# A change to a kernel

A Trainium2 kernel in raw Bass. Each change is traced through the code before it is run; then its result is given, and at the end why.

## The kernel

This version passes the check below. Parts that the changes do not touch are left out, as marked.

~~~python
import numpy as np
import concourse.bass as bass
from concourse import mybir
from contextlib import ExitStack
B, S_IN, F_IN = 64, 375, 16
PATCH, STRIDE, D = 16, 8, 64
T = (S_IN - PATCH) // STRIDE + 1
NH, NKV, HD = 8, 4, 8
E, HID = 8, 128
NR = 16
NL = 2
C = 4
PP = B // 2 // C
W = PP * T
LEVELS = (2, 4, 8, 16)
GT = 120
GROUPS_OF_TOKENS = W // GT
RT = 2 * GROUPS_OF_TOKENS
DECAY = -0.6065306597126334
SS_SCALE = 2.0 ** 20
NEG = -1.0e30
GROUPS = [
# ... lines 23 to 31 left out
COL, GROUP_OF, N_CONST = {}, {}, 0
GROUP_RANGE = []
# ... lines 34 to 39 left out
    GROUP_RANGE.append((_start, N_CONST))
VECS = ["tok_b", "gamma", "beta", "b_w", "b_a", "k_k", "k_a", "r_k", "gn_w", "gn_b", "bi", "bo",
        "eps_ln", "eps_gn", "zero", "ten_ln2", "mix0", "mix1", "mix2", "mix3", "mix4", "mix5", "eidx", "shared",
        "cw_mid", "cw_low", "rb_mid", "rb_low", "feat0", "feat1", "tok0", "tok1", "tok", "early0", "early1"]
H_, N_ = 0, W
def slot(i):
    return i * W
ATT_, Q_, KX_, PB_ = W, 5 * W, 6 * W, 14 * W
VD_ = PB_ + 1024
PT_ = VD_ + PP * 2 * NKV * 18
XT_ = PT_ + 1024
CH = T + 1
PH, HW = PP // 2, W // 2
CW_PARTS = ((0, 0, GT), (2, 0, GT), (1, 0, HW - GT), (1, HW - GT, GT))
HG = NH // 2
UNITS = PP // 2
HA = 4
M4_, L_, TT_, U_, Y_ = slot(11), slot(9), slot(3), slot(19), slot(3)
KR_ = slot(1)
X_, VT_, LT_, TB_, SA_ = ((slot(5), slot(7)), (slot(1), slot(17)), (slot(10), slot(15)),
                               (slot(5), slot(7)), (slot(5), slot(19)))
WG1_ = slot(19) + PP * D
ARENA = WG1_ + 2 * PP * 128
CW_ = slot(13) + 160
G_ = (slot(6), slot(17))
SEMS = """rb_steps r_steps g_steps cst0 cst1 cst2 cst3 cst4 cst_bf ids psum0 init oneka rb_split
r_id r_oh wsI wsum
tok_mm tok_y h0 ln_xc ln_sq ln_var ln_log ln_rs ln_out
q_mm q_mul q_sum k_mm k_mul k_sum kx_lo kx v_mm vd s_mm s_max s_sub s_exp pt_mm pt_ev pv_mm o_rec att
attT_mm attT wo_mm h1
gate_mm g_sub g_exp cw cwT_mm c_hi c_r c_mid cwT b2_mm b2_add
hid_mm gelu y_mm cwb_mm cwb y_mul acc
delta xi xa xi_late rk_mm rk vw_mm vw aw_mm aw_aa aw_sg ab_mm ab g_hid g_sig gg_mm gg cs ep em kk0 kk_sq kk_mm kk_cl kk_ln kk_rs
kk bt0 bt tk kp kt kr1 krr krb bon0 bon_mm bon vt_mm vt vd_hi
m_mm m_ev lv1 tt1 ltb ttb lt32 sab x_mm x_ev t_mm t_ev u_mm u_ev y_mm2 y_ev z_mm z_ev w_mm sa o_mm o_ev
gn_a bonb gn_g ro_mm h3 f_mm f_relu r_mm r_relu fo_mm fo out_done""".split()
LNS = ["lt", "l1", "l2", "l3", "gn", "l4"]
SEMS += [f"x{c}" for c in range(C)] + [f"wg{l}_{c}" for l in range(NL) for c in range(C)]
LAG = 2
def schedule():
    order = []
    def stage(*steps):
        for name, i in steps:
            order.extend((name, i, c) for c in range(C))
    def norm(k):
        stage(("mean", k), ("var", k))
# ... lines 86 to 129 left out
ORDER = schedule()
COUNT = {}
for _name, _i, _c in ORDER:
    COUNT[_name, _i, _c] = 1 + sum(1 for key in COUNT if key[0] == _name)
def audio_tower(nc, xT, consts, masks_bf, route, wr, out):
    fp32, bf16, i32 = mybir.dt.float32, mybir.dt.bfloat16, mybir.dt.int32
    ALU, ACT, AX = mybir.AluOpType, mybir.ActivationFunctionType, mybir.AxisListType
    ctx = ExitStack()
    with ctx:
        def sb(name, shape, dt):
            return ctx.enter_context(nc.sbuf_tensor(name, shape, dt))
        sem = {n: ctx.enter_context(nc.semaphore(n)) for n in SEMS}
        K = sb("K", [128, N_CONST], fp32)
        KB = sb("KB", [128, 128 + T + E * 128], bf16)
# ... lines 144 to 149 left out
        rb_split = sb("rb_split", [3 * (NR + 1), 2, NL * 128], bf16)
        smax = sb("smax", [128, C, 2 * NH], fp32)
        orec = sb("orec", [128, C, 2 * NH], fp32)
        oneka = sb("oneka", [128, 1], fp32)
        PS = ctx.enter_context(nc.psum_tensor("PS", [128, 2 * C, 512], fp32))
        def k(name, lo=0, hi=None, p0=0, p1=128):
            o, w = COL[name]
            return K[p0:p1, o + lo:o + (w if hi is None else hi)]
        def vec(name):
            o = COL["vecs"][0] + VECS.index(name)
            return K[:, o:o + 1]
        def a(c, off, n=W, p0=0, p1=128):
            return arena[p0:p1, c, off:off + n]
        def pair(ap, t=T):
            return ap.rearrange("q (p t) -> q p t", t=t)
        def bank(c, b, n=W, lo=0, p0=0, p1=128):
            return PS[p0:p1, 2 * c + b, lo:lo + n]
        def twin(c, lo=0):
            return PS[:, 2 * c:2 * c + 2, lo:lo + HW]
        def both(c, n=W):
            return PS[:, 2 * c:2 * c + 2, 0:n]
        def over_pairs(ap, n=PP):
            return ap.unsqueeze(1).broadcast_to([ap.shape[0], n, ap.shape[1]])
        def half(c, off, j, lo, n, rows=T):
            return arena[64 * j:64 * j + rows, c, off + lo:off + lo + n]
        def halves(ap):
            return ap.rearrange("q (b w) -> q b w", b=2)
        def to_bank(c, b, n, j, i, rows):
            return PS[64 * j:64 * j + rows, 2 * c + b, n * i:n * i + n]
        def kr(c):
            return a(c, KR_, 2 * W).rearrange("q (p u t) -> q p u t", u=2, t=T)
        def m2(c):
            return a(c, M4_, 4 * W).rearrange("q (p u t) -> q p u t", u=4, t=T)[:, :, 2, :]
        def values_of(c, hh):
            vd = a(c, VD_, PP * 2 * NKV * 18, 64 * hh, 64 * hh + 64).rearrange("q (x u) -> q x u", u=18)
            source = bank(c, 0, 512, 0, 64 * hh, 64 * hh + 64).rearrange("q (x d) -> q x d", d=HD)
            return vd[:, :, 9 * hh:9 * hh + HD], vd[:, :, 9 * hh + HD], source
        def gate(r, n=C * RT * E):
            return a(0, slot(14) + C * RT * E * r, n)
        def part_bf(c, i):
            return a(c, slot(i), W // 2).bitcast(bf16)
        rtmp = a(0, ARENA - 4 * B, 4 * B, 0, 1).rearrange("q (r b) -> q r b", b=B)
        identb, maskb, selb = KB[:, 0:128], KB[:, 128:128 + T], KB[:, 128 + T:]
        LN_EXP = "natural_log_exp_and_others"
        NORM_SLOTS = {p: (slot(2), slot(3)) for p in LNS}
        NORM_SLOTS["gn"] = (slot(10), slot(17))
        block = ctx.enter_context(nc.Block())
        @block.sync
        def _(sp):
            def load_consts(g):
                lo, hi = GROUP_RANGE[g]
                sp.dma_start(K[:, lo:hi], consts[:, lo:hi]).then_inc(sem[f"cst{g}"], 16)
            load_consts(0)
            for c in range(C):
                sp.dma_start(a(c, XT_, 2 * PP * CH), xT[:, c, :]).then_inc(sem[f"x{c}"], 16)
            sp.dma_start(rid[:], route[0:1, :]).then_inc(sem["ids"], 16)
            sp.dma_start(ridb[:], route[0:1, :].broadcast_to([3 * (NR + 1), B])).then_inc(sem["ids"], 16)
            load_consts(1)
            sp.dma_start(KB[:], masks_bf).then_inc(sem["cst_bf"], 16)
            for g in (4, 2, 3):
                load_consts(g)
# ... lines 211 to 220 left out
                            dst = WG0[:, 2 * PP * c + n, :] if l == 0 else a(c, WG1_ + 128 * n, 128)
                            sp.dma_start(dst, wr[:, bass.ds(e * 128 + l * (NR + 1) * 128, 128)]).then_inc(
                                sem[f"wg{l}_{c}"], 16)
            for c in range(C):
                sp.wait_ge(sem["fo"], c + 1)
                sp.dma_start(out[:, c * W:(c + 1) * W], a(c, slot(6))).then_inc(sem["out_done"], 16)
            sp.wait_ge(sem["out_done"], 16 * C)
        @block.gpsimd
        def _(pool):
            g = nc.gpsimd
            for c in range(C):
                g.memset(a(c, PB_, 1024), 1.0)
                g.memset(a(c, VD_, PP * 2 * NKV * 18), 0.0).then_inc(sem["init"], 1)
            def shared_plus_identity():
                pool.wait_ge(sem["cst4"], 16)
                pool.wait_ge(sem["cst1"], 16)
                for l in range(NL):
                    ws = k("Ws", 128 * l, 128 * l + 128)
                    g.tensor_tensor(ws, ws, k("identf"), ALU.add).then_inc(sem["wsI"], 1)
            def add_shared(l, c):
                pool.wait_ge(sem["wsI"], l + 1)
                pool.wait_ge(sem[f"wg{l}_{c}"], 16 * 2 * PP)
                w = WG0[:, 2 * PP * c:2 * PP * (c + 1), :] if l == 0 else a(c, WG1_, 2 * PP * 128).rearrange(
                    "q (b n) -> q b n", n=128)
                shared = k("Ws", 128 * l, 128 * l + 128).unsqueeze(1).broadcast_to([128, 2 * PP, 128])
                g.tensor_tensor(w, w, shared, ALU.add).then_inc(sem["wsum"], 1)
            for name, i, c in ORDER:
                n = COUNT[name, i, c]
                if name == "q":
                    pool.wait_ge(sem["q_mul"], n)
                    g.tensor_tensor(a(c, Q_), a(c, Q_), a(c, slot(3)), ALU.add).then_inc(sem["q_sum"], 1)
                elif name == "k":
                    pool.wait_ge(sem["k_mul"], n)
                    g.tensor_tensor(a(c, slot(4)), a(c, slot(4)), a(c, PT_), ALU.add).then_inc(sem["k_sum"], 1)
                elif name == "s":
                    pool.wait_ge(sem["k_sum"], COUNT["k", 0, c])
                    g.tensor_tensor(a(c, KX_ + 2 * i * W, 2 * W).rearrange("q (p h t) -> q p h t", p=2, t=T)[:, :, HA:NH],
                                    pair(a(c, slot(4) + 2 * i * T, 2 * T)).unsqueeze(2).broadcast_to([128, 2, NH - HA, T]),
# ... lines 259 to 264 left out
                elif name == "y":
                    pool.wait_ge(sem["y_mul"], n)
                    if i:
                        pool.wait_ge(sem["acc"], COUNT["y", i - 1, c])
                    g.tensor_tensor(a(c, H_), a(c, H_), a(c, slot(3 + i % 2)), ALU.add).then_inc(sem["acc"], 1)
                elif name == "mixes":
                    pool.wait_ge(sem["xa"], n)
                    for u in (4, 5):
                        last = g.tensor_tensor(a(c, slot(3 + u)), a(c, slot(3 + u)), a(c, N_), ALU.add)
                    last.then_inc(sem["xi_late"], 1)
                elif name == "kb":
                    pool.wait_ge(sem["kk"], n)
                    g.tensor_tensor(a(c, slot(5)), a(c, slot(3)), a(c, slot(15)), ALU.mult).then_inc(sem["bt0"], 1)
                    pool.wait_ge(sem["bt0"], n)
                    g.tensor_tensor(a(c, slot(5)), a(c, slot(5)), a(c, slot(14)), ALU.mult).then_inc(sem["bt"], 1)
                elif name == "m":
                    pool.wait_ge(sem["m_ev"], n)
                    p0, p1 = i * PP // 2, (i + 1) * PP // 2
                    tt = a(c, TT_, 2 * W).rearrange("q (p u t) -> q p u t", u=2, t=T)[:, p0:p1]
                    m4 = a(c, M4_, 4 * W).rearrange("q (p u t) -> q p u t", u=4, t=T)[:, p0:p1]
                    g.tensor_tensor(tt[:, :, 0, :], pair(a(c, L_))[:, p0:p1], over_pairs(k("negm1"), PP // 2), ALU.mult)
                    g.tensor_tensor(tt[:, :, 1, :], m4[:, :, 2, :], over_pairs(k("negm1T"), PP // 2),
                                    ALU.mult).then_inc(sem["lv1"], 1)
                    pool.wait_ge(sem["lv1"], n)
                    tt2 = a(c, TT_ + 2 * p0 * T, W).rearrange("q (p t) -> q p t", t=2 * T)
                    g.tensor_tensor(tt2, tt2, over_pairs(k("eye2"), PP // 2), ALU.add).then_inc(sem["tt1"], 1)
                elif name == "lx" and i == 0:
                    add_shared(1, c)
                elif name == "var" and LNS[i] == "gn":
                    pool.wait_ge(sem["gn_a"], c + 1)
                    g.tensor_tensor(a(c, slot(10)), a(c, slot(10)), a(c, slot(16)), ALU.mult).then_inc(sem["gn_g"], 1)
        @block.scalar
        def _(act):
            s = nc.scalar
            loaded = [None]
            def tables(name):
                if loaded[0] != name:
                    s.preload_act_table_set(name)
                    loaded[0] = name
            tables(LN_EXP)
            act.wait_ge(sem["cst0"], 16)
            for name, i, c in ORDER:
                n = COUNT[name, i, c]
# ... lines 308 to 317 left out
                elif name == "var":
# ... lines 319 to 323 left out
                    else:
                        s.activation(halves(a(c, sq)), twin(c, HW), ACT.Ln, bias=vec("eps_ln")).then_inc(sem["ln_log"], 1)
                    act.wait_ge(sem["ln_log"], n)
                    s.activation(a(c, sq), a(c, sq), ACT.Exp, scale=-0.5).then_inc(sem["ln_rs"], 1)
                elif name == "kx":
                    act.wait_ge(sem["k_sum"], COUNT["k", 0, c])
                    for h in range(HA):
                        last = s.activation(a(c, KX_, PP * W).rearrange("q (p h t) -> q p h t", h=NH, t=T)[:, :, h, :],
                                            pair(a(c, slot(4))), ACT.Copy, scale=k("headmask", h, h + 1))
                    last.then_inc(sem["kx_lo"], 1)
                elif name == "v":
                    if c == 0:
                        act.wait_ge(sem["init"], C)
                    act.wait_ge(sem["v_mm"], n)
                    to, ones, source = values_of(c, 1)
                    s.copy(ones, vec("tok")[64:128, :].broadcast_to([64, PP * 2 * NKV]))
                    s.activation(to, source, ACT.Copy, scale=vec("tok")[64:128, :]).then_inc(sem["vd_hi"], 1)
                elif name == "e":
                    pb = a(c, PB_, 1024).rearrange("q (h t) -> q h t", t=64)[:, :, 0:T]
                    tables(LN_EXP)
                    act.wait_ge(sem["s_sub"], COUNT["s", i, c])
                    s.activation(pb, pb, ACT.Exp).then_inc(sem["s_exp"], 1)
                elif name == "t":
                    act.wait_ge(sem["pt_mm"], n)
                    s.copy(a(c, PT_, 1024).rearrange("q (b r t) -> q b r t", b=2, t=64)[:, :, :, 0:T],
                           both(c, 512).rearrange("q b (r t) -> q b r t", t=64)[:, :, :, 0:T]).then_inc(sem["pt_ev"], 1)
                elif name == "attT":
                    act.wait_ge(sem["attT_mm"], n)
                    s.copy(a(c, slot(4)), bank(c, 0)).then_inc(sem["attT"], 1)
                elif name == "top2":
                    tables(LN_EXP)
                    act.wait_ge(sem["g_sub"], n)
                    s.activation(gate(0), gate(0), ACT.Exp).then_inc(sem["g_exp"], 1)
                elif name == "cwT":
                    act.wait_ge(sem["cwT_mm"], n)
                    s.copy(part_bf(c, 10), bank(c, 1)).then_inc(sem["c_hi"], 1)
                elif name == "cw2":
                    act.wait_ge(sem["c_r"], n)
                    s.copy(part_bf(c, 11), a(c, slot(5))).then_inc(sem["c_mid"], 1)
                elif name == "hid":
                    tables("gelu_and_others")
# ... lines 365 to 367 left out
                elif name == "cb":
                    act.wait_ge(sem["cwb_mm"], n)
                    s.copy(a(c, slot(8 + i % 2)), bank(c, 1)).then_inc(sem["cwb"], 1)
                elif name == "mixes":
                    act.wait_ge(sem["delta"], n)
                    for u in (4, 5):
                        last = s.activation(a(c, slot(3 + u)), a(c, slot(2)), ACT.Copy, scale=vec(f"mix{u}"))
                    last.then_inc(sem["xa"], 1)
                elif name == "rk":
                    act.wait_ge(sem["rk_mm"], n)
                    s.copy(a(c, slot(9), 2 * W).rearrange("q (u b w) -> q u b w", u=2, b=2),
                           both(c).rearrange("q b (u w) -> q u b w", u=2)).then_inc(sem["rk"], 1)
                elif name == "vw":
                    tables("sigmoid_and_others")
                    act.wait_ge(sem["vw_mm"], n)
                    s.copy(halves(a(c, slot(11))), twin(c))
                    s.activation(halves(a(c, slot(12))), twin(c, HW), ACT.Tanh).then_inc(sem["vw"], 1)
                    act.wait_ge(sem["kk0"], n)
                    s.activation(a(c, slot(4)), a(c, slot(3)), ACT.Square).then_inc(sem["kk_sq"], 1)
                elif name == "aw":
                    tables("sigmoid_and_others")
                    act.wait_ge(sem["aw_aa"], n)
                    s.activation(halves(a(c, slot(14))), twin(c, HW), ACT.Sigmoid, bias=vec("b_w")).then_inc(sem["aw_sg"], 1)
                elif name == "ab":
                    tables("sigmoid_and_others")
                    act.wait_ge(sem["ab_mm"], n)
                    s.activation(a(c, slot(15)), bank(c, 0), ACT.Sigmoid, bias=vec("b_a")).then_inc(sem["ab"], 1)
                elif name == "gh":
                    tables("sigmoid_and_others")
                    act.wait_ge(sem["g_hid"], n)
                    s.activation(halves(a(c, slot(16), 2 * W)), both(c), ACT.Sigmoid).then_inc(sem["g_sig"], 1)
                elif name == "gg":
                    act.wait_ge(sem["gg_mm"], n)
                    s.copy(a(c, slot(16)), bank(c, 0)).then_inc(sem["gg"], 1)
                elif name == "kk":
                    tables(LN_EXP)
                    act.wait_ge(sem["cs"], n)
                    s.activation(a(c, slot(13)), a(c, slot(12)), ACT.Exp, scale=DECAY).then_inc(sem["ep"], 1)
                    act.wait_ge(sem["kp"], n)
                    s.activation(a(c, slot(14)), a(c, slot(12)), ACT.Exp, scale=-DECAY).then_inc(sem["em"], 1)
                    act.wait_ge(sem["kk_cl"], n)
                    s.activation(a(c, slot(4)), a(c, slot(4)), ACT.Ln, scale=SS_SCALE).then_inc(sem["kk_ln"], 1)
                    act.wait_ge(sem["kk_ln"], n)
# ... lines 411 to 437 left out
                elif name == "u":
                    act.wait_ge(sem["u_mm"], n)
                    s.copy(a(c, U_, 512), bank(c, 0, 512)).then_inc(sem["u_ev"], 1)
                elif name == "y2":
                    act.wait_ge(sem["ttb"], n)
                    act.wait_ge(sem["y_mm2"], n)
                    s.copy(a(c, Y_, 512), bank(c, 1, 512)).then_inc(sem["y_ev"], 1)
                elif name == "z":
                    act.wait_ge(sem["z_mm"], n)
# ... lines 447 to 450 left out
                elif name == "o":
                    act.wait_ge(sem["o_mm"], n)
                    s.copy(a(c, slot(9)), bank(c, 0)).then_inc(sem["o_ev"], 1)
                elif name == "f":
                    act.wait_ge(sem["f_mm"], n)
# ... lines 456 to 461 left out
        def _(dve):
            v = nc.vector
            for b in range(2 * C):
                last = v.memset(PS[:, b, :], 1.0)
            last.then_inc(sem["psum0"], 1)
            dve.wait_ge(sem["cst0"], 16)
            v.tensor_scalar(oneka[:], vec("k_a"), -1.0, 1.0, ALU.mult, ALU.add).then_inc(sem["oneka"], 1)
            def route_ids():
                rows = 3 * (NR + 1)
                dve.wait_ge(sem["ids"], 32)
                v.tensor_scalar(rtmp[:, 0, :], rid[:], 0.0, None, ALU.is_ge).then_inc(sem["r_steps"], 1)
                v.tensor_scalar(rtmp[:, 1, :], rid[:], float(NR - 1), None, ALU.is_le).then_inc(sem["r_steps"], 1)
                v.tensor_scalar(rtmp[:, 2, :], rid[:], float(-NR), None, ALU.add).then_inc(sem["r_steps"], 1)
                v.tensor_scalar(oneh[:], ridb[:], vec("eidx")[0:rows, :], vec("shared")[0:rows, :],
                                ALU.is_equal, ALU.max).then_inc(sem["r_oh"], 1)
                dve.wait_ge(sem["r_steps"], 2)
                v.tensor_tensor(rtmp[:, 3, :], rtmp[:, 0, :], rtmp[:, 1, :], ALU.mult).then_inc(sem["r_steps"], 1)
                dve.wait_ge(sem["r_steps"], 4)
                v.tensor_tensor(rtmp[:, 0, :], rtmp[:, 3, :], rtmp[:, 2, :], ALU.mult).then_inc(sem["r_steps"], 1)
                dve.wait_ge(sem["r_steps"], 5)
                v.tensor_scalar(ride[:], rtmp[:, 0, :], float(NR), None, ALU.add).then_inc(sem["r_id"], 1)
            def split_biases():
                rows = 3 * (NR + 1)
                dve.wait_ge(sem["cst4"], 16)
                rb = k("Rb", 0, NL * 128, 0, rows)
                hi, out_ = rb_split[:, 0, :], rb_split[:, 1, :]
                v.tensor_copy(hi, rb).then_inc(sem["rb_steps"], 1)
                dve.wait_ge(sem["rb_steps"], 1)
                v.scalar_tensor_tensor(out=rb, in0=hi, scalar=vec("rb_mid")[0:rows, :], in1=rb, op0=ALU.mult,
                                       op1=ALU.add).then_inc(sem["rb_steps"], 1)
                dve.wait_ge(sem["rb_steps"], 2)
                v.tensor_copy(hi, rb).then_inc(sem["rb_steps"], 1)
                dve.wait_ge(sem["rb_steps"], 3)
                v.scalar_tensor_tensor(out=out_, in0=hi, scalar=vec("rb_low")[0:rows, :], in1=rb, op0=ALU.mult,
                                       op1=ALU.add).then_inc(sem["rb_split"], 1)
            route_ids()
            small = RT * E
            for name, i, c in ORDER:
                n = COUNT[name, i, c]
                if name == "var":
                    out_, sq = NORM_SLOTS[LNS[i]]
                    dst = out_ if LNS[i] in ("lt", "gn") else N_
                    dve.wait_ge(sem["ln_rs"], n)
                    if LNS[i] == "gn":
                        v.tensor_tensor(a(c, dst), bank(c, 0), a(c, sq), ALU.mult).then_inc(sem["ln_out"], 1)
                    else:
                        v.tensor_tensor(halves(a(c, dst)), twin(c), halves(a(c, sq)), ALU.mult).then_inc(sem["ln_out"], 1)
                    if LNS[i] == "lt":
                        dve.wait_ge(sem["ln_out"], n)
                        v.tensor_scalar(a(c, H_), a(c, dst), vec("gamma"), vec("beta"), ALU.mult,
                                        ALU.add).then_inc(sem["h0"], 1)
                    if LNS[i] == "gn":
                        dve.wait_ge(sem["ln_out"], n)
                        dve.wait_ge(sem["bonb"], c + 1)
                        v.scalar_tensor_tensor(out=a(c, dst), in0=a(c, dst), scalar=vec("gn_w"), in1=a(c, slot(8)),
                                               op0=ALU.mult, op1=ALU.add).then_inc(sem["gn_a"], 1)
                    if LNS[i] == "l3":
                        d, x = pair(a(c, slot(2))), pair(a(c, N_))
                        dve.wait_ge(sem["ln_out"], n)
                        v.tensor_tensor(d[:, :, 1:T], x[:, :, 0:T - 1], x[:, :, 1:T], ALU.subtract)
                        v.tensor_scalar(d[:, :, 0:1], x[:, :, 0:1], -1.0, None, ALU.mult).then_inc(sem["delta"], 1)
                        dve.wait_ge(sem["delta"], c + 1)
                        for u in (0, 2, 3, 1):
                            last = v.scalar_tensor_tensor(out=a(c, slot(3 + u)), in0=a(c, slot(2)),
                                                          scalar=vec(f"mix{u}"), in1=a(c, N_), op0=ALU.mult, op1=ALU.add)
                            last.then_inc(sem["xi"], 1)
                elif name in ("q", "k"):
                    if c == 0:
                        dve.wait_ge(sem["cst1"], 16)
                    d0, d1 = (Q_, slot(3)) if name == "q" else (slot(4), PT_)
                    dve.wait_ge(sem[f"{name}_mm"], n)
                    for to, lo, angle in ((d0, 0, f"cos{name}"), (d1, HW, f"sin{name}")):
                        last = v.tensor_tensor(
                            a(c, to).rearrange("q (b p t) -> q b p t", b=2, t=T),
                            twin(c, lo).rearrange("q b (p t) -> q b p t", t=T),
                            k(angle).unsqueeze(1).unsqueeze(1).broadcast_to([128, 2, PH, T]), ALU.mult)
                    last.then_inc(sem[f"{name}_mul"], 1)
                elif name == "v":
                    if c == 0:
                        dve.wait_ge(sem["init"], C)
                    dve.wait_ge(sem["v_mm"], n)
                    to, ones, source = values_of(c, 0)
                    v.tensor_copy(ones, vec("tok")[0:64, :].broadcast_to([64, PP * 2 * NKV]))
                    v.tensor_scalar(to, source, vec("tok")[0:64, :], None, ALU.mult).then_inc(sem["vd"], 1)
                elif name == "s":
                    sc = both(c).rearrange("q j (h t) -> q j h t", t=T)
                    mx = smax[:, c, :].rearrange("q (j h) -> q j h", j=2)
                    dve.wait_ge(sem["s_mm"], n)
                    v.tensor_reduce(mx, sc, AX.X, ALU.max).then_inc(sem["s_max"], 1)
                    dve.wait_ge(sem["s_max"], n)
                    v.tensor_tensor(a(c, PB_, 1024).rearrange("q (j h t) -> q j h t", j=2, t=64)[:, :, :, 0:T], sc,
                                    mx.unsqueeze(3).broadcast_to([128, 2, NH, T]), ALU.subtract).then_inc(sem["s_sub"], 1)
                elif name == "pv":
                    o = bank(c, 1, 512).rearrange("q (g u) -> q g u", u=64)[:, :, T:T + 18].rearrange(
                        "q g (h u) -> q g h u", u=HD + 1)
                    rec = orec[:, c, :].rearrange("q (g h) -> q g h", h=2).unsqueeze(3)
                    dve.wait_ge(sem["pv_mm"], n)
                    v.reciprocal(rec, o[:, :, :, HD:HD + 1]).then_inc(sem["o_rec"], 1)
                    dve.wait_ge(sem["o_rec"], n)
                    v.tensor_tensor(a(c, ATT_ + 2 * i * D, 2 * D).rearrange("q (g h d) -> q g h d", h=2, d=HD),
                                    o[:, :, :, 0:HD], rec.broadcast_to([128, 2 * NKV, 2, HD]), ALU.mult).then_inc(sem["att"], 1)
                    if (i, c) == (UNITS // 2, 0):
                        split_biases()
                elif name == "wo":
                    dve.wait_ge(sem["wo_mm"], n)
                    v.tensor_tensor(halves(a(c, H_)), halves(a(c, H_)), twin(c), ALU.add).then_inc(sem["h1"], 1)
                elif name == "top2":
                    dve.wait_ge(sem["cst2"], 16)
                    dve.wait_ge(sem["gate_mm"], C)
                    steps = [0]
                    def step(instruction):
                        steps[0] += 1
                        instruction.then_inc(sem["g_steps"], 1)
                        dve.wait_ge(sem["g_steps"], steps[0])
                    def rows(r):
                        return gate(r).rearrange("q (r e) -> q r e", e=E)
                    def chunks(ap):
                        return ap.rearrange("q (c p e) -> q c p e", c=C, e=E)
                    def wide(ap):
                        return ap.unsqueeze(2).broadcast_to([128, C * RT, E])
# ... lines 582 to 605 left out
                        def thrice(r):
                            return gate(r)[:, cc * small:(cc + 1) * small].rearrange(
                                "q (p e) -> q p e", e=E).unsqueeze(2).broadcast_to([128, RT, 3, E])
                        v.tensor_tensor(a(cc, CW_, 3 * small).rearrange("q (p r e) -> q p r e", r=3, e=E), thrice(1),
                                        thrice(0), ALU.mult).then_inc(sem["cw"], 1)
                elif name == "cwT":
                    dve.wait_ge(sem["c_hi"], n)
                    v.scalar_tensor_tensor(out=a(c, slot(5)), in0=part_bf(c, 10), scalar=vec("cw_mid"), in1=bank(c, 1),
                                           op0=ALU.mult, op1=ALU.add).then_inc(sem["c_r"], 1)
                elif name == "cw2":
                    dve.wait_ge(sem["c_mid"], n)
                    v.scalar_tensor_tensor(out=part_bf(c, 12), in0=part_bf(c, 11), scalar=vec("cw_low"),
                                           in1=a(c, slot(5)), op0=ALU.mult, op1=ALU.add).then_inc(sem["cwT"], 1)
                elif name == "b2":
                    dve.wait_ge(sem["b2_mm"], n)
                    v.tensor_tensor(a(c, H_), a(c, H_), bank(c, 0), ALU.add).then_inc(sem["b2_add"], 1)
                elif name == "y":
                    dve.wait_ge(sem["y_mm"], n)
# ... lines 624 to 630 left out
                        dve.wait_ge(sem["cst3"], 16)
                        dve.wait_ge(sem["oneka"], 1)
                    dve.wait_ge(sem["rk"], n)
                    v.tensor_scalar(a(c, slot(3)), a(c, slot(10)), vec("k_k"), None, ALU.mult).then_inc(sem["kk0"], 1)
                elif name == "aw":
                    dve.wait_ge(sem["aw_mm"], n)
                    v.tensor_copy(halves(a(c, slot(13))), twin(c)).then_inc(sem["aw_aa"], 1)
                    dve.wait_ge(sem["aw_sg"], n)
                    v.tensor_tensor_scan(a(c, slot(12)), k("reset"), a(c, slot(14)), 0.0, ALU.mult,
                                         ALU.add).then_inc(sem["cs"], 1)
                elif name == "gh":
                    dve.wait_ge(sem["ab"], n)
                    dve.wait_ge(sem["cs"], n)
# ... lines 644 to 648 left out
                    dve.wait_ge(sem["g_hid"], n)
# ... lines 650 to 653 left out
                    dve.wait_ge(sem["kk_mm"], n)
                    v.tensor_scalar(a(c, slot(4)), bank(c, 1), float(D), 1e-24, ALU.mult,
                                    ALU.max).then_inc(sem["kk_cl"], 1)
                elif name == "kb":
                    dve.wait_ge(sem["em"], n)
                    v.tensor_tensor(a(c, slot(7)), a(c, slot(10)), a(c, slot(14)), ALU.mult).then_inc(sem["kt"], 1)
                    dve.wait_ge(sem["kk_rs"], n)
# ... lines 661 to 681 left out
                elif name == "lx":
# ... lines 683 to 685 left out
                    v.tensor_tensor(x.rearrange("q j (p t) -> q j p t", t=T),
                                    pair(bank(c, 0)).unsqueeze(1).broadcast_to([128, 2, PP, T]),
                                    level.unsqueeze(2).broadcast_to([128, 2, PP, T]), ALU.mult).then_inc(sem["x_ev"], 1)
                elif name == "lt":
                    dve.wait_ge(sem["t_mm"], n)
# ... lines 691 to 696 left out
                elif name == "w":
                    dve.wait_ge(sem["w_mm"], n)
                    v.tensor_tensor(a(c, Y_, 512), a(c, Y_, 512), bank(c, 1, 512), ALU.subtract).then_inc(sem["sa"], 1)
                    dve.wait_ge(sem["sa"], 2 * n - 1)
                    v.tensor_scalar(a(c, SA_[1], 512), a(c, Y_, 512), vec("tok1"), None, ALU.mult).then_inc(sem["sa"], 1)
                elif name == "ro":
                    dve.wait_ge(sem["ro_mm"], n)
                    v.tensor_tensor(a(c, H_), a(c, H_), bank(c, 0), ALU.add).then_inc(sem["h3"], 1)
                elif name == "fo":
                    dve.wait_ge(sem["fo_mm"], n)
                    v.scalar_tensor_tensor(out=a(c, slot(6)), in0=bank(c, 0), scalar=vec("bo"), in1=a(c, H_), op0=ALU.add,
                                           op1=ALU.add).then_inc(sem["fo"], 1)
        @block.tensor
        def _(pe):
            def mm(o, l, r, start=True, stop=True):
                return nc.tensor.matmul(o, l, r, start=start, stop=stop)
            def two_tiles(o, l, r, start=True, stop=True):
                for j in range(2):
                    last = mm(o[64 * j:64 * j + 64], l[:, 64 * j:64 * j + 64], r, start=start, stop=stop)
                return last
            def m4(c, p, u):
                return a(c, M4_ + (4 * p + u) * T, T)
            def tt(c, p, u):
                return a(c, TT_ + (2 * p + u) * T, T)
            def four_tiles(c, lo, l, src):
                for row in range(2):
                    for col in range(2):
                        p0, p1 = 64 * row, 64 * row + 64
                        last = mm(bank(c, row, HW, lo, 64 * col, 64 * col + 64), l[p0:p1, p0:p1],
                                  a(c, src + HW * col, HW, p0, p1))
                return last
            def half_and_half(c, lo, l, src):
                for b in range(2):
                    last = two_tiles(bank(c, b, HW, lo), l, a(c, src + HW * b, HW))
                return last
            def turned(c, l, src0, src1):
                for b, src in ((0, src0), (1, src1)):
                    for j in range(2):
                        last = mm(bank(c, 0, HW, HW * b, 64 * j, 64 * j + 64), l, a(c, src + HW * j, HW))
                return last
            def at(p, j):
                return (j * PH + p % PH) * T
            pairs = [(i, j) for i in range(PP) for j in range(2)]
            quads = [(row, col) for row in range(2) for col in range(2)]
            pe.wait_ge(sem["psum0"], 1)
            pe.wait_ge(sem["cst0"], 16)
            for name, i, c in ORDER:
                n = COUNT[name, i, c]
# ... lines 745 to 752 left out
                elif name == "mean":
# ... lines 754 to 758 left out
                    else:
                        four_tiles(c, 0, k("cent"), H_).then_inc(sem["ln_xc"], 1)
                elif name == "var":
                    pe.wait_ge(sem["ln_sq"], COUNT["mean", i, c])
# ... lines 763 to 765 left out
                    else:
                        half_and_half(c, HW, k("mean"), sq).then_inc(sem["ln_var"], 1)
                elif name == "q":
                    if c == 0:
                        pe.wait_ge(sem["cst1"], 16)
                    pe.wait_ge(sem["ln_out"], COUNT["var", 1, c])
                    four_tiles(c, 0, k("wq"), N_)
                    four_tiles(c, HW, k("wqr"), N_).then_inc(sem["q_mm"], 1)
                elif name == "k":
                    pe.wait_ge(sem["q_mul"], n)
                    four_tiles(c, 0, k("wk"), N_)
                    four_tiles(c, HW, k("wkr"), N_).then_inc(sem["k_mm"], 1)
                elif name == "v":
                    pe.wait_ge(sem["k_mul"], n)
# ... lines 780 to 787 left out
                            pe.wait_ge(sem["cst_bf"], 16)
# ... lines 789 to 791 left out
                        pe.wait_ge(sem["vd"], c + 1)
# ... lines 793 to 830 left out
                elif name == "wo":
                    pe.wait_ge(sem["attT"], n)
                    four_tiles(c, 0, k("wo"), slot(4)).then_inc(sem["wo_mm"], 1)
                elif name == "gate":
                    if c == 0:
                        pe.wait_ge(sem["cst2"], 16)
                    pe.wait_ge(sem["ln_out"], COUNT["var", 2, c])
                    for g in range(GROUPS_OF_TOKENS):
# ... lines 839 to 852 left out
                elif name == "hid":
                    if i == 0:
                        pe.wait_ge(sem["g_steps"], 1)
                    elif i == 1:
                        pe.wait_ge(sem["gelu"], COUNT["hid", 0, c])
# ... lines 858 to 867 left out
                        pe.wait_ge(sem["cwb"], COUNT["cb", i - 1, c])
                    two_tiles(bank(c, 1), selb[:, i * 128:i * 128 + 128], part_bf(c, 12)).then_inc(sem["cwb_mm"], 1)
                elif name == "y":
                    if i == 0:
                        pe.wait_ge(sem["b2_add"], n)
                    pe.wait_ge(sem["gelu"], COUNT["hid", min(i + 1, E - 1), c])
                    if i == E - 1:
                        pe.wait_ge(sem["y_mul"], COUNT["y", i - 1, c])
                    turned(c, k("w2", i * D, i * D + D), G_[i % 2], G_[i % 2] + W).then_inc(sem["y_mm"], 1)
                elif name == "rk":
                    if c == 0:
                        pe.wait_ge(sem["cst3"], 16)
                    pe.wait_ge(sem["xi"], 4 * n)
                    four_tiles(c, 0, k("Wr"), slot(3))
                    four_tiles(c, HW, k("Wk"), slot(5)).then_inc(sem["rk_mm"], 1)
                elif name == "vw":
                    pe.wait_ge(sem["rk"], n)
                    four_tiles(c, 0, k("Wvf"), slot(6))
                    four_tiles(c, HW, k("Aw"), slot(4)).then_inc(sem["vw_mm"], 1)
                elif name == "aw":
                    pe.wait_ge(sem["xi_late"], n)
                    pe.wait_ge(sem["vw"], n)
                    four_tiles(c, 0, k("Aa"), slot(7))
                    half_and_half(c, HW, k("Bw"), slot(12)).then_inc(sem["aw_mm"], 1)
                elif name == "ab":
                    pe.wait_ge(sem["aw_sg"], n)
                    two_tiles(bank(c, 0), k("Ba"), a(c, slot(13))).then_inc(sem["ab_mm"], 1)
                elif name == "gh":
                    pe.wait_ge(sem["ab"], n)
                    pe.wait_ge(sem["aw_sg"], n)
                    for j in range(2):
                        last = mm(bank(c, j), k("Ag", 0, 128, 64 * j, 64 * j + 64), half(c, slot(8), j, 0, W, 64))
                    last.then_inc(sem["g_hid"], 1)
                elif name == "gg":
                    pe.wait_ge(sem["g_sig"], n)
                    turned(c, k("Bg"), slot(16), slot(17)).then_inc(sem["gg_mm"], 1)
                elif name == "kk":
                    pe.wait_ge(sem["kk_sq"], n)
                    two_tiles(bank(c, 1), k("mean"), a(c, slot(4))).then_inc(sem["kk_mm"], 1)
                elif name == "bon":
                    pe.wait_ge(sem["bon0"], n)
                    pe.wait_ge(sem["kk_cl"], n)
                    two_tiles(bank(c, 1), k("mean"), a(c, slot(8))).then_inc(sem["bon_mm"], 1)
                elif name == "m":
# ... lines 912 to 994 left out
                        pe.wait_ge(sem["cst4"], 16)
                        pe.wait_ge(sem["r_oh"], 1)
                        pe.wait_ge(sem["rb_split"], 1)
# ... lines 998 to 1025 left out
def shape_constants():
# ... lines 1027 to 1031 left out
    cos = np.tile(np.cos(emb).T, (2 * NH, 1)).astype(np.float32)
    sin = np.tile(np.sin(emb).T, (2 * NH, 1)).astype(np.float32)
    sign = np.tile(np.where(np.arange(HD) < HD // 2, -1.0, 1.0), 2 * NH)[:, None].astype(np.float32)
# ... lines 1035 to 1043 left out
    z["desc"] = np.tile(float(E) - np.arange(E)[None, :], (128, 1))
    z["reset"] = np.tile((np.arange(W) % T != 0)[None, :], (128, 1))
# ... lines 1046 to 1061 left out
def kernel(**inputs):
# ... lines 1063 to 1068 left out
    def bd(m):
        o = np.zeros((128, 2 * m.shape[1]), np.float32)
        o[:64, :m.shape[1]] = m
        o[64:, m.shape[1]:] = m
        return o
    def dup(m):
        return np.concatenate([m, m], 0)
# ... lines 1076 to 1078 left out
    wq, wk = inp["L0_attn_Wq"], inp["L0_attn_Wk"][kvrow]
    cst.update(
        tokA=wt[:, :128].T, tokB=wt[:, 128:].T, wq=bd(wq.T), wqr=bd(wq[rot].T), wk=bd(wk.T), wkr=bd(wk[rot].T),
        wv=bd(inp["L0_attn_Wv"].T), wo=bd(inp["L0_attn_Wo"].T), gw=bd(inp["L0_ffn_gate_w"]),
        gb=np.tile(inp["L0_ffn_gate_b"][None], (128, 1)), b1=inp["L0_ffn_b1"].T,
        w1=dup(inp["L0_ffn_W1"].transpose(1, 0, 2).reshape(D, -1)),
        w2=inp["L0_ffn_W2"].transpose(1, 0, 2).reshape(HID, -1),
        Wr=bd(inp["L1_attn_W_r"]), Wk=bd(inp["L1_attn_W_k"]), Wvf=bd(inp["L1_attn_W_v"]),
        Aw=bd(inp["L1_attn_A_w"]), Bw=bd(inp["L1_attn_B_w"]), Aa=bd(inp["L1_attn_A_a"]), Ba=bd(inp["L1_attn_B_a"]),
# ... lines 1088 to 1095 left out
        at = part * (NR + 1)
# ... lines 1097 to 1135 left out
    args = [nc.dram_tensor(n, v.shape, _mybir.dt.from_np(v.dtype), kind="ExternalInput").ap() for n, v in arrays.items()]
    args.append(nc.dram_tensor("out", (128, C * W), _mybir.dt.float32, kind="ExternalOutput").ap())
# ... lines 1138 to 1142 left out
~~~

## The check

Each version is built for the chip and then run in the instruction-level simulator with its race detector on. The run must end, and the outputs must be finite and agree with the reference within bounds. A version can fail by a data race, a semaphore race, a deadlock, NaN or inf, wrong values, a read of memory that it has not written, or a refusal by the build. The simulator fills memory that was never written with NaN and refuses most reads of bytes that still belong to an earlier tile. The race detector takes semaphore waits and drains, with what follows from them, as order. Queue order serves between TensorE's matmuls and transposes, except in the row-tile case below; on another engine it does not order a compute instruction's write after an earlier compute instruction's read, whatever the distance. It also counts as data races, when nothing orders them, two engines on one PSUM bank and 32-partition quadrant, reads included; two matmuls from different row tiles of one tiling mode into one bank and quadrant; and two Pool instructions in which different Q7 cores both read or both write the same 16 partitions, the cores being counted from each operand's start partition. A wait on an engine's compute instruction covers its earlier compute instructions. Most reads of SBUF or PSUM bytes last written under another tensor's name are refused, padding included.

## Change 1, to the kernel above

~~~diff
--- before.py
+++ after.py
@@ -49,6 +49,7 @@
 PT_ = VD_ + PP * 2 * NKV * 18
 XT_ = PT_ + 1024
 CH = T + 1
+MIXED = ("wq", "wqr", "wk")
 PH, HW = PP // 2, W // 2
 CW_PARTS = ((0, 0, GT), (2, 0, GT), (1, 0, HW - GT), (1, HW - GT, GT))
 HG = NH // 2
@@ -69,7 +70,7 @@
 attT_mm attT wo_mm h1
 gate_mm g_sub g_exp cw cwT_mm c_hi c_r c_mid cwT b2_mm b2_add
 hid_mm gelu y_mm cwb_mm cwb y_mul acc
-delta xi xa xi_late rk_mm rk vw_mm vw aw_mm aw_aa aw_sg ab_mm ab g_hid g_sig gg_mm gg cs ep em kk0 kk_sq kk_mm kk_cl kk_ln kk_rs
+wmix delta xi xa xi_late rk_mm rk vw_mm vw aw_mm aw_aa aw_sg ab_mm ab g_hid g_sig gg_mm gg cs ep em kk0 kk_sq kk_mm kk_cl kk_ln kk_rs
 kk bt0 bt tk kp kt kr1 krr krb bon0 bon_mm bon vt_mm vt vd_hi
 m_mm m_ev lv1 tt1 ltb ttb lt32 sab x_mm x_ev t_mm t_ev u_mm u_ev y_mm2 y_ev z_mm z_ev w_mm sa o_mm o_ev
 gn_a bonb gn_g ro_mm h3 f_mm f_relu r_mm r_relu fo_mm fo out_done""".split()
@@ -183,7 +184,7 @@
         def values_of(c, hh):
             vd = a(c, VD_, PP * 2 * NKV * 18, 64 * hh, 64 * hh + 64).rearrange("q (x u) -> q x u", u=18)
             source = bank(c, 0, 512, 0, 64 * hh, 64 * hh + 64).rearrange("q (x d) -> q x d", d=HD)
-            return vd[:, :, 9 * hh:9 * hh + HD], vd[:, :, 9 * hh + HD], source
+            return vd[:, :, 9 * hh:9 * hh + HD], source
         def gate(r, n=C * RT * E):
             return a(0, slot(14) + C * RT * E * r, n)
         def part_bf(c, i):
@@ -231,6 +232,13 @@
             for c in range(C):
                 g.memset(a(c, PB_, 1024), 1.0)
                 g.memset(a(c, VD_, PP * 2 * NKV * 18), 0.0).then_inc(sem["init"], 1)
+                pool.wait_ge(sem["init"], 3 * c + 1)
+                for hh in range(2):
+                    if hh:
+                        pool.wait_ge(sem["init"], 3 * c + 2)
+                    ones = a(c, VD_, PP * 2 * NKV * 18, 64 * hh, 64 * hh + T).rearrange("q (x u) -> q x u", u=18)
+                    g.memset(ones[:, :, 9 * hh + HD], 1.0).then_inc(sem["init"], 1)
+                pool.wait_ge(sem["init"], 3 * c + 3)
             def shared_plus_identity():
                 pool.wait_ge(sem["cst4"], 16)
                 pool.wait_ge(sem["cst1"], 16)
@@ -333,10 +341,9 @@
                     last.then_inc(sem["kx_lo"], 1)
                 elif name == "v":
                     if c == 0:
-                        act.wait_ge(sem["init"], C)
+                        act.wait_ge(sem["init"], 3 * C)
                     act.wait_ge(sem["v_mm"], n)
-                    to, ones, source = values_of(c, 1)
-                    s.copy(ones, vec("tok")[64:128, :].broadcast_to([64, PP * 2 * NKV]))
+                    to, source = values_of(c, 1)
                     s.activation(to, source, ACT.Copy, scale=vec("tok")[64:128, :]).then_inc(sem["vd_hi"], 1)
                 elif name == "e":
                     pb = a(c, PB_, 1024).rearrange("q (h t) -> q h t", t=64)[:, :, 0:T]
@@ -494,6 +501,12 @@
                 dve.wait_ge(sem["rb_steps"], 3)
                 v.scalar_tensor_tensor(out=out_, in0=hi, scalar=vec("rb_low")[0:rows, :], in1=rb, op0=ALU.mult,
                                        op1=ALU.add).then_inc(sem["rb_split"], 1)
+            def mixed_weights():
+                dve.wait_ge(sem["cst3"], 16)
+                dve.wait_ge(sem["q_mm"], C)
+                dve.wait_ge(sem["k_mm"], C)
+                for m, (name, u) in enumerate((("Wr", 0), ("Wk", 2), ("Aw", 1))):
+                    v.tensor_scalar(k(MIXED[m]), k(name), vec(f"mix{u}"), None, ALU.mult).then_inc(sem["wmix"], 1)
             route_ids()
             small = RT * E
             for name, i, c in ORDER:
@@ -521,10 +534,8 @@
                         v.tensor_tensor(d[:, :, 1:T], x[:, :, 0:T - 1], x[:, :, 1:T], ALU.subtract)
                         v.tensor_scalar(d[:, :, 0:1], x[:, :, 0:1], -1.0, None, ALU.mult).then_inc(sem["delta"], 1)
                         dve.wait_ge(sem["delta"], c + 1)
-                        for u in (0, 2, 3, 1):
-                            last = v.scalar_tensor_tensor(out=a(c, slot(3 + u)), in0=a(c, slot(2)),
-                                                          scalar=vec(f"mix{u}"), in1=a(c, N_), op0=ALU.mult, op1=ALU.add)
-                            last.then_inc(sem["xi"], 1)
+                        v.scalar_tensor_tensor(out=a(c, slot(6)), in0=a(c, slot(2)), scalar=vec("mix3"), in1=a(c, N_),
+                                               op0=ALU.mult, op1=ALU.add).then_inc(sem["xi"], 1)
                 elif name in ("q", "k"):
                     if c == 0:
                         dve.wait_ge(sem["cst1"], 16)
@@ -538,10 +549,9 @@
                     last.then_inc(sem[f"{name}_mul"], 1)
                 elif name == "v":
                     if c == 0:
-                        dve.wait_ge(sem["init"], C)
+                        dve.wait_ge(sem["init"], 3 * C)
                     dve.wait_ge(sem["v_mm"], n)
-                    to, ones, source = values_of(c, 0)
-                    v.tensor_copy(ones, vec("tok")[0:64, :].broadcast_to([64, PP * 2 * NKV]))
+                    to, source = values_of(c, 0)
                     v.tensor_scalar(to, source, vec("tok")[0:64, :], None, ALU.mult).then_inc(sem["vd"], 1)
                 elif name == "s":
                     sc = both(c).rearrange("q j (h t) -> q j h t", t=T)
@@ -565,6 +575,8 @@
                 elif name == "wo":
                     dve.wait_ge(sem["wo_mm"], n)
                     v.tensor_tensor(halves(a(c, H_)), halves(a(c, H_)), twin(c), ALU.add).then_inc(sem["h1"], 1)
+                    if c == C - 1:
+                        mixed_weights()
                 elif name == "top2":
                     dve.wait_ge(sem["cst2"], 16)
                     dve.wait_ge(sem["gate_mm"], C)
@@ -718,13 +730,16 @@
                 return a(c, M4_ + (4 * p + u) * T, T)
             def tt(c, p, u):
                 return a(c, TT_ + (2 * p + u) * T, T)
-            def four_tiles(c, lo, l, src):
+            def four_tiles(c, lo, l, src, start=True, stop=True):
                 for row in range(2):
                     for col in range(2):
                         p0, p1 = 64 * row, 64 * row + 64
                         last = mm(bank(c, row, HW, lo, 64 * col, 64 * col + 64), l[p0:p1, p0:p1],
-                                  a(c, src + HW * col, HW, p0, p1))
+                                  a(c, src + HW * col, HW, p0, p1), start=start, stop=stop)
                 return last
+            def mixed(c, lo, l, m):
+                four_tiles(c, lo, l, N_, stop=False)
+                return four_tiles(c, lo, k(MIXED[m]), slot(2), start=False)
             def half_and_half(c, lo, l, src):
                 for b in range(2):
                     last = two_tiles(bank(c, b, HW, lo), l, a(c, src + HW * b, HW))
@@ -877,13 +892,15 @@
                 elif name == "rk":
                     if c == 0:
                         pe.wait_ge(sem["cst3"], 16)
-                    pe.wait_ge(sem["xi"], 4 * n)
-                    four_tiles(c, 0, k("Wr"), slot(3))
-                    four_tiles(c, HW, k("Wk"), slot(5)).then_inc(sem["rk_mm"], 1)
+                        pe.wait_ge(sem["wmix"], 3)
+                    pe.wait_ge(sem["delta"], n)
+                    mixed(c, 0, k("Wr"), 0)
+                    mixed(c, HW, k("Wk"), 1).then_inc(sem["rk_mm"], 1)
                 elif name == "vw":
                     pe.wait_ge(sem["rk"], n)
+                    pe.wait_ge(sem["xi"], n)
                     four_tiles(c, 0, k("Wvf"), slot(6))
-                    four_tiles(c, HW, k("Aw"), slot(4)).then_inc(sem["vw_mm"], 1)
+                    mixed(c, HW, k("Aw"), 2).then_inc(sem["vw_mm"], 1)
                 elif name == "aw":
                     pe.wait_ge(sem["xi_late"], n)
                     pe.wait_ge(sem["vw"], n)
~~~

### Trace

1. Hunks in order.
- `MIXED` names three K column blocks, and `wmix` is a new semaphore.
- `values_of` no longer returns the ones column.
- Pool init adds two memsets of 1.0 per chunk inside VD, with waits. `init` now counts 3 per chunk.
- ACT and DVE in `v` wait `3 * C` and lose the ones copies.
- `mixed_weights()` on DVE writes K blocks wq, wqr, wk from Wr, Wk, Aw. It is called at `wo`, c = 3.
- DVE at l3 writes only slot(6) of the mixed inputs, with one `xi` per chunk.
- `four_tiles` takes flags, and `mixed` adds two passes into one PSUM region.
- PE `rk` waits `wmix` and `delta`. PE `vw` waits `xi` and reads N_ and slot(2).

2. Sizes. T = 359//8 + 1 = 45, PP = 64/2/4 = 8, W = 360, HW = 180. VD has 8·2·4·18 = 1152 columns, that is 64 groups of 18. `ones[:, :, 9*hh+HD]` picks column 8 for hh 0 and 17 for hh 1, giving shape [45, 64] with step 18. The last element is 63·18+17 = 1151, inside VD. Partitions are 0..44 and 64..108. The operands are fp32 SBUF, which Pool may write.

3. Do the Pool memsets race between Q7 cores? The full memset starts at partition 0, so its core 4 writes 64..79. The hh 1 memset starts at 64, so counted from its start core 0 writes 64..79.
- c = 0: the VD memset makes init 1. `wait_ge(init, 3*c+1)` = 1 precedes hh 0, which makes 2. `wait_ge(init, 2)` precedes hh 1, which makes 3. Then comes the wait for 3.
- c = 1: the PB and VD memsets both start at 0, so their cores agree. VD makes 4, and the waits are 4, 5, 6.
- c = 3: the waits are 10, 11, 12.

The Trainium skill's GPSIMD page asks for exactly such a semaphore wait where cores differ. The final wait also covers later Pool operations. Closed.

4. Does the increment count admit an early pass? Only Pool increments `init` in the printed lines, each time but the first after its own wait. `3 * C` = 12 is the true total, and both consumers wait for it at c == 0, before their first write into VD. Closed for printed users; the partly left-out PE `v` body is not judged.

5. Is the ones column seen by PE and is its value right? Pool writes it, then DVE waits init 12 and increments `vd`, and PE waits `vd`, c+1. The upper half goes through ACT and `vd_hi`, whose PE wait is in left-out lines, as before. DVE and ACT now write only columns 9hh..9hh+7, apart from the ones. Formerly the ones were `vec("tok")`. Its construction is left out, but it also scales padded token rows, and T = 45 rows per half is what its use implies. Rows 45..63 and 109..127 keep the memset 0, so nothing is unwritten. Values agree if tok is the 0/1 token mask; the name and the use as a mask fit that.

6. `mixed_weights`: are targets free? wq and wqr are read by PE through `q_mm`, and wk by `k_mm`. The increment sits on the wkr tiles, issued after wk, and a wait covers earlier matmuls. DVE waits for both to reach C = 4, one increment per chunk. The DMA that filled cst1 was awaited by DVE at q, c = 0. The sources Wr and Wk are in the group PE guards with `cst3`, and Aw is read in `vw` after the same wait. DVE now waits cst3 itself. `vecs` came with cst0, awaited at the top. Could this block? SP issues groups 4, 2, 3 without any printed wait before them, and q_mm and k_mm of all chunks must precede `wo`. There is no cycle.

7. Shapes of those copies. `four_tiles` slices `l[p0:p1, p0:p1]` up to 128 for all of wq, wqr, wk, Wr, Wk, Aw, and each is a `bd` block of 128 columns for m of 64 columns. The tensor_scalar operands match. The three instructions write distinct blocks, each with an increment, so total 3. PE waits 3 before the first `rk`; later chunks and `vw` follow on the same engine. Closed.

8. Algebra. Formerly slot(3+u) = delta·mix_u + N. matmul gives lhsT.T @ rhs, so scaling lhsT rows by a per-partition mix equals scaling rhs rows. m 0 is Wr with u 0, formerly slot(3). m 1 is Wk with u 2, formerly slot(5). m 2 is Aw with u 1, formerly slot(4). All three match. `mixed` uses N_ with the plain weight and slot(2), which is delta, with the scaled one.

9. PSUM flags, chunk c, rk.
- Pass 1, start True: row 0, col 0 goes to bank 2c, partitions 0..63, columns 0..179; row 0, col 1 to partitions 64..127. Row 1 goes to bank 2c+1.
- Pass 2, start False, same regions: bits are set, so it adds.
- Then `mixed(c, HW, ...)` with start True clears the whole bank's bits over those quadrants. Does that lose columns 0..179? Only bits are cleared, not data, and that group had finished both passes. Columns 180..359 are then written and accumulated.

In vw the Wvf group finishes before the Aw group opens. No two groups are open together. Closed.

10. Row tiles in one bank? Row 0 always targets bank 2c and row 1 bank 2c+1, in both passes. Same-tile repeats are TensorE queue order. No collision.

11. rk's weaker wait. `delta` n = c+1 comes from the second delta instruction. DVE had already waited `ln_out`, so N_ is written and the twin(c) read of the banks is finished; ACT's read of the upper half fed `ln_rs`, awaited by DVE. PE may overwrite both banks. Both delta instructions are covered by the later one's increment.

12. vw now reads slot(2) and N_ later. Does somebody overwrite them first? ACT at rk writes slots 9 and 10; DVE kk0 writes slot(3); ACT at vw writes 11, 12 and 4 after `vw_mm`. Pool mixes only reads N_. KR_ = slot(1) covers slots 1 and 2, a real danger. The krr/kr1 writes belong to later work, partly left out. On DVE, the `aw` branch waits `aw_mm`, which follows `vw_mm` on PE. Pool's kb waits `kk`, later still. The printed chain protects them.

13. Removed writes to slots 3, 4, 5. kk0 overwrites slot(3), last read by DVE's l3 multiply and squared input; DVE waited `ln_out` after it. ACT's Square into slot(4) waits `vw_mm` and `kk0`, behind the expert sums that fed l3. Pool's slot(5) write waits `kk`. No printed reader still expects the mixed inputs there.

14. `xi`: one DVE increment per chunk, and PE waits n = c+1 at vw before reading slot(6), whose write carries the increment. At c = 0, 1 and 3 the values are 1, 2, 4. No printed wait still asks for 4n. Semaphores stay below the 256 on the core, of which some are reserved.

15. Weighing: no fault follows from the printed lines. The riskiest new access is the vw read of slot(2)/N_ beside KR_, closed by `dve.wait_ge(sem["aw_mm"], n)`. Next is the Pool memset at partition 64, closed by its `init` waits. Remaining doubt lies in tok's value and left-out readers. The forecast is a pass.

Verdict before the run: it passes the check (chance of passing: 87 in 100).

### Result

The version passed the check.

## Why change 1 passed

A near version failed with a data race:

~~~text
RaceCondition: Serialization hazard (Pool instruction with Q7 core 0 writing SBUF partitions 64-79 then Pool instruction with Q7 core 4 writing SBUF partitions 64-79): the earlier instruction is Pool instruction #8 and engine Pool is only synchronized with Pool instructions through #6 when the current instruction issues; two Q7 cores both reading, or both writing, the same 16 SBUF partitions at the same time can corrupt data and hang the Pool engine (seen on trn2 hardware). Make the Pool engine wait for the earlier instruction's completion before it issues the current one.
Earlier instruction:
[cut]
~~~

From that version to this one (the hunks that bear on the fault; 7 others are left out):

~~~diff
--- before.py
+++ after.py
@@ -63,5 +64,5 @@
 CW_ = slot(13) + 160
 G_ = (slot(6), slot(17))
-SEMS = """rb_steps r_steps g_steps cst0 cst1 cst2 cst3 cst4 cst_bf ids psum0 vd_zero init oneka rb_split
+SEMS = """rb_steps r_steps g_steps cst0 cst1 cst2 cst3 cst4 cst_bf ids psum0 init oneka rb_split
 r_id r_oh wsI wsum
 tok_mm tok_y h0 ln_xc ln_sq ln_var ln_log ln_rs ln_out
@@ -231,10 +232,12 @@
             for c in range(C):
                 g.memset(a(c, PB_, 1024), 1.0)
-                g.memset(a(c, VD_, PP * 2 * NKV * 18), 0.0).then_inc(sem["vd_zero"], 1)
-                pool.wait_ge(sem["vd_zero"], c + 1)
+                g.memset(a(c, VD_, PP * 2 * NKV * 18), 0.0).then_inc(sem["init"], 1)
+                pool.wait_ge(sem["init"], 3 * c + 1)
                 for hh in range(2):
+                    if hh:
+                        pool.wait_ge(sem["init"], 3 * c + 2)
                     ones = a(c, VD_, PP * 2 * NKV * 18, 64 * hh, 64 * hh + T).rearrange("q (x u) -> q x u", u=18)
-                    last = g.memset(ones[:, :, 9 * hh + HD], 1.0)
-                last.then_inc(sem["init"], 1)
+                    g.memset(ones[:, :, 9 * hh + HD], 1.0).then_inc(sem["init"], 1)
+                pool.wait_ge(sem["init"], 3 * c + 3)
             def shared_plus_identity():
                 pool.wait_ge(sem["cst4"], 16)
@@ -339,5 +342,5 @@
                 elif name == "v":
                     if c == 0:
-                        act.wait_ge(sem["init"], C)
+                        act.wait_ge(sem["init"], 3 * C)
                     act.wait_ge(sem["v_mm"], n)
                     to, source = values_of(c, 1)
@@ -543,5 +550,5 @@
                 elif name == "v":
                     if c == 0:
-                        dve.wait_ge(sem["init"], C)
+                        dve.wait_ge(sem["init"], 3 * C)
                     dve.wait_ge(sem["v_mm"], n)
                     to, source = values_of(c, 0)
~~~

The weakest place is the chunk boundary in Pool's initialisation. The `hh` = 1 memset starts at partition 64, so Q7 core 0 writes 64-79. The next chunk's `g.memset(a(c, PB_, 1024), 1.0)` starts at 0, so core 4 writes 64-79. Different bytes do not help: the rule, stated by the check and the message, concerns the same 16 partitions. Now `pool.wait_ge(sem["init"], 3 * c + 3)` stands between them; for chunks 0 to 3 it waits for 3, 6, 9 and 12.

The near version waited only on `vd_zero`, after the VD memset, and had nothing after the `hh` loop. Its message fits: likely #6 is the VD memset, #7 the `hh` = 0 memset and #8 the `hh` = 1 memset, followed by the next chunk's PB memset; the message does not name the buffers.

The wait `3 * c + 2` is not what the message calls for: the `hh` = 0 memset covers 0-44 and the `hh` = 1 memset 64-108, which share no partitions. It keeps the increments one at a time. The `3 * c + 1` wait orders the VD memset before the ones, as `vd_zero` did. ACT and DVE wait for `3 * C`, which is 12, the full total.

On a chip. No chip run of this version is shown, and a pass in the simulator leaves that open.

The trace in hindsight. The forecast was right. Step 3 decided it: it counted cores from the start partition, ran the `init` values correctly, and closed later Pool work with the final wait, though it never named the pair of `hh` = 1 memset and next PB memset.

False in step 3: the GPSIMD page "asks for exactly such a semaphore wait where cores differ". That page speaks of reading partitions that a different core wrote; the write-write rule here comes from the check and the message.

Step 5 guessed that `tok` is a 0/1 mask. Steps 6, 7, 11 and 12 lean partly on left-out groups, shapes and writers; the pass settles these doubts for the simulator only. Step 15 ranked the `vw` read above the place the near run shows.

To carry over. When a Pool instruction with a nonzero start partition is added inside a loop, map its Q7 cores from that start and check it against the Pool instructions before and after it, including the first one of the next trip, for a wait or an explicit drain between any two in which different cores both read or both write the same 16 partitions.
